# A change to a kernel

A Trainium2 kernel in raw Bass. Each change is traced through the code before it is run; then its result is given, and at the end why.

## The inputs

From the reference program:

~~~python
kernel_name = 'mk_vit_tower_d1_tok_img256_r4_5933b8'
~~~

The reference program's inputs, by name, type and shape:

~~~text
x: float32 [64, 1, 96, 96]
L0_tok_weight: float32 [1600, 64]
L0_tok_bias: float32 [64]
L0_attn_ln1_g: float32 [64]
L0_attn_ln1_b: float32 [64]
L0_attn_qkv_w: float32 [64, 192]
L0_attn_qkv_b: float32 [192]
L0_attn_bias_table: float32 [1023]
L0_attn_scale: float32 []
L0_attn_proj_w: float32 [64, 64]
L0_attn_proj_b: float32 [64]
L0_attn_ln2_g: float32 [64]
L0_attn_ln2_b: float32 [64]
L0_ffn_gate_w: float32 [64, 16]
L0_ffn_gate_b: float32 [16]
L0_ffn_w1: float32 [16, 64, 128]
L0_ffn_w2: float32 [16, 64, 128]
L0_ffn_w3: float32 [16, 128, 64]
~~~

## The kernel

This version passes the check below.

~~~python
from contextlib import ExitStack
import concourse.bass as bass
from concourse import mybir
ALU = mybir.AluOpType
ACT = mybir.ActivationFunctionType
F32 = mybir.dt.float32
F32R = mybir.dt.float32r
U32 = mybir.dt.uint32
AX_X = mybir.AxisListType.X
IMAGES, SIDE = 64, 96
PH, PW, STRIDE = 64, 25, 12
SEQ = (SIDE - PW) // STRIDE + 1
C = 64
COLS = STRIDE * (SEQ - 1) + PW
HCOLS = (COLS + 1) // 2
HSTEP = STRIDE // 2
TAPS = (PW + 1) // 2
TILE_IMAGES = 16
TOK = TILE_IMAGES * SEQ
TILES = IMAGES // TILE_IMAGES
CHUNK = 2
CHUNKS = TILES // CHUNK
CTOK = CHUNK * TOK
ALL = TILES * TOK
MASKED = -1.0e30
EXPERTS, HIDDEN, TOP = 16, 128, 2
GROUP = EXPERTS
EPS = 1e-5
FFN_COLS = 2 * GROUP * HIDDEN + GROUP * C
WARM = 9
FIRST_TAPS, FOLD_TAP = 5, 8
F = (2, 3, 5, 2)
KEEP, KEEP1 = 12, 2
PAIRS = EXPERTS // 2
LOW_ROW = 32
UPS = ([(0, p) for p in range(6)] + [(1, 0), (0, 6), (1, 1), (0, 7)] + [(1, p) for p in range(2, PAIRS)])
SMALL, SMALL_COLS = {}, 0
for _name, _rows, _n in (("tokb", 128, 1), ("ln1_b", C, 1), ("ln1_g", C, 1), ("scale", TOK, 1), ("qkv", C + 1, 3 * C),
                         ("proj", C + 1, C), ("ln2_g", C + 1, C), ("ln2_b", TOK, C), ("rel", TOK, SEQ),
                         ("gate_w", 128, EXPERTS), ("gate_b", 1, EXPERTS)):
    SMALL[_name] = (_rows, SMALL_COLS, _n)
    SMALL_COLS += _n
def vit_tower(nc, img_in, tokw_in, small_in, ffn_in, out):
    with ExitStack() as ctx:
        def sb(name, shape, dt=F32):
            return ctx.enter_context(nc.sbuf_tensor(name, shape, dt))
        def bank(name):
            return ctx.enter_context(nc.psum_tensor(name, [128, 512], F32))
        def two_banks(name):
            return ctx.enter_context(nc.psum_tensor(name, [128, 2, 512], F32))
        def sem(name):
            return ctx.enter_context(nc.semaphore(name))
        ps_up = [two_banks("ps_c"), two_banks("ps_a")]
        ps_c, ps_a = [[pair[:, c, :] for c in range(CHUNKS)] for pair in ps_up]
        ps_b = [bank(f"ps_b{c}") for c in range(CHUNKS)]
        ps_p = bank("ps_p")
        ps_d = bank("ps_d")
        ps_y = ps_d
        ps_o = [ps_p, ps_d]
        img = sb("img", [128, IMAGES, HCOLS])
        tokw = sb("tokw", [128, TAPS, C])
        small = sb("small", [128, SMALL_COLS])
        warm = sb("warm", [128, 512], mybir.dt.bfloat16)
        ident = sb("ident", [128, 128])
        fold2 = sb("fold2", [128, C])
        half_neg = sb("half_neg", [128, TILES])
        lnL = sb("lnL", [C + 1, C + 1])
        wT = sb("wT", [C, 3, C + 1])
        G = sb("G", [C + 1, C + 1])
        projm = sb("projm", [C + 1, 1])
        projX = sb("projX", [C + 1, 2 * C])
        VW = sb("VW", [C + 1, 2 * C])
        relmask = sb("relmask", [TOK, TOK])
        ones_row = sb("ones_row", [1, TOK])
        iota16 = sb("iota16", [TOK, EXPERTS])
        gT = sb("gT", [128, CHUNKS, TOK])
        h0b = sb("h0b", [TOK, TILES, C])
        y = sb("y", [TOK, TILES, C])
        yT = sb("yT", [C + 1, ALL])
        Z = sb("Z", [C + 1, ALL])
        V = sb("V", [TOK + 1, TILES, 2 * C])
        P = sb("P", [TOK, TILES, TOK + 1])
        PT = sb("PT", [TOK + 1, TILES, TOK])
        h1 = sb("h1", [TOK, TILES, C])
        x3 = sb("x3", [TOK, TILES, 2, C])
        xT = sb("xT", [128, ALL])
        stats = sb("stats", [TOK, 3, TILES, 6])
        mv = sb("mv", [TOK, 3, TILES, 2])
        ve = sb("ve", [TOK, 3, TILES])
        rstd = sb("rstd", [TOK, 3, TILES])
        nmax = sb("nmax", [TOK, TILES])
        eps_sum2 = sb("eps_sum2", [TOK, TILES])
        top8 = sb("top8", [TOK, TILES, 8])
        idx8 = sb("idx8", [TOK, TILES, 8], U32)
        gap = sb("gap", [TOK, TILES])
        tnh = sb("tnh", [TOK, TILES])
        wtop = sb("wtop", [TOK, TILES, TOP])
        hot = sb("hot", [TOK, TILES, TOP, EXPERTS])
        disp = sb("disp", [TOK, TILES, EXPERTS])
        dT = sb("dT", [LOW_ROW + EXPERTS, ALL], F32R)
        both = sb("both", [LOW_ROW + EXPERTS, PAIRS, 2, C], F32R)
        xd = sb("xd", [128, PAIRS, ALL])
        w12 = sb("w12", [128, 2, PAIRS, HIDDEN])
        w3 = sb("w3", [128, EXPERTS * C])
        sil = sb("sil", [HIDDEN, PAIRS, 2, ALL])
        hid = sb("hid", [HIDDEN, PAIRS, 2, ALL])
        ysum = sb("ysum", [128, ALL])
        res = sb("res", [TOK, TILES, C])
        def part(name):
            rows, c0, n = SMALL[name]
            return small[0:rows, c0:c0 + n]
        tokb, lnb, g1col, qkvR, projR, g2row, b2row, scale_c, rel_rows, gate_w, gate_row = (
            part(n) for n in ("tokb", "ln1_b", "ln1_g", "qkv", "proj", "ln2_g", "ln2_b", "scale", "rel",
                              "gate_w", "gate_b"))
        def up_weights(i, h, p):
            return w12[h * C:(h + 1) * C, i, p, :]
        def w3_of(e):
            return w3[:, e * C:(e + 1) * C]
        s_tokw, s_tokw2, s_small, s_out = sem("s_tokw"), sem("s_tokw2"), sem("s_small"), sem("s_out")
        s_img = [sem(f"s_img{t}") for t in range(TILES)]
        s_w, s_w3 = [sem("s_w1"), sem("s_w2")], sem("s_w3")
        warm_ready = sem("warm_ready")
        pool_const = sem("pool_const")
        ident_ready = sem("ident_ready")
        mask_ready = sem("mask_ready")
        half_ready = sem("half_ready")
        ones_ready = sem("ones_ready")
        fold_ready = sem("fold_ready")
        lnL_ready = sem("lnL_ready")
        projX_ready = sem("projX_ready")
        wT_psum, wT_ready = sem("wT_psum"), sem("wT_ready")
        GV_psum, GV_ready = sem("GV_psum"), sem("GV_ready")
        conv_done, gelu_done, h0_done = sem("conv_done"), sem("gelu_done"), sem("h0_done")
        ve_ready, rstd_ready = sem("ve_ready"), sem("rstd_ready")
        h0b_ready = sem("h0b_ready")
        y_ready, yT_psum, yT_ready = sem("y_ready"), sem("yT_psum"), sem("yT_ready")
        Z_psum, Z_ready, V_psum, V_ready = sem("Z_psum"), sem("Z_ready"), sem("V_psum"), sem("V_ready")
        score_done, max_ready, exp_done = sem("score_done"), sem("max_ready"), sem("exp_done")
        PT_psum, PT_ready = sem("PT_psum"), sem("PT_ready")
        attn_done, h1_ready, x3_ready = sem("attn_done"), sem("h1_ready"), sem("x3_ready")
        xT_psum, xT_ready = sem("xT_psum"), sem("xT_ready")
        logit_done, gap_ready, tanh_done = sem("logit_done"), sem("gap_ready"), sem("tanh_done")
        disp_ready, dT_psum, dT_high, dT_ready = sem("disp_ready"), sem("dT_psum"), sem("dT_high"), sem("dT_ready")
        both_ready, D_psum, xd_ready = sem("both_ready"), sem("D_psum"), sem("xd_ready")
        gates_up, silu_done = sem("gates_up"), sem("silu_done")
        values_up, hid_ready = sem("values_up"), sem("hid_ready")
        down_done, ysum_ready = sem("down_done"), sem("ysum_ready")
        res_psum, res_ready = sem("res_psum"), sem("res_ready")
        dve_step = sem("dve_step")
        pool_step = sem("pool_step")
        out_dst = out.rearrange("(t i) n d -> (i n) t d", t=TILES)
        block = ctx.enter_context(nc.Block())
        @block.sync
        def _(sp):
            sp.dma_start(tokw[:, 0:FIRST_TAPS, :], tokw_in[:, 0:FIRST_TAPS, :]).then_inc(s_tokw, 16)
            for t in range(TILES):
                b = slice(t * TILE_IMAGES, (t + 1) * TILE_IMAGES)
                sp.dma_start(img[:, b, :], img_in[t]).then_inc(s_img[t], 16)
                if t == CHUNK - 1:
                    sp.dma_start(tokw[:, FIRST_TAPS:TAPS, :], tokw_in[:, FIRST_TAPS:TAPS, :]).then_inc(s_tokw2, 16)
                    sp.dma_start(small[:], small_in).then_inc(s_small, 16)
            for i in range(2):
                for h in range(2):
                    rows, c0 = slice(h * C, (h + 1) * C), (i * EXPERTS + h * PAIRS) * HIDDEN
                    sp.dma_start(w12[rows, i, :, :],
                                 ffn_in[0, rows, c0:c0 + PAIRS * HIDDEN].rearrange("k (p h) -> k p h", p=PAIRS)
                                 ).then_inc(s_w[i], 16)
            sp.dma_start(w3[:], ffn_in[0, :, 2 * EXPERTS * HIDDEN:FFN_COLS]).then_inc(s_w3, 16)
            sp.wait_ge(res_ready, CHUNKS)
            sp.dma_start(out_dst, res[:]).then_inc(s_out, 16)
            sp.wait_ge(s_out, 16)
        @block.gpsimd
        def _(pool):
            n_step = [0]
            def link(ins):
                n_step[0] += 1
                ins.then_inc(pool_step, 1)
                pool.wait_ge(pool_step, n_step[0])
            nc.gpsimd.memset(half_neg[:], -0.5).then_inc(half_ready, 1)
            link(nc.gpsimd.memset(ident[:], 0.0))
            nc.gpsimd.affine_select(out=ident[:], in_=ident[:], compare_op=ALU.not_equal, fill=1.0, base=0,
                                    pattern=[[-1, 128]], channel_multiplier=1).then_inc(ident_ready, 1)
            nc.gpsimd.memset(ones_row[:], 1.0).then_inc(ones_ready, 1)
            pool.wait_ge(s_small, 16)
            rel_b = rel_rows.rearrange("p (a j) -> p a j", a=1).to_broadcast([TOK, TILE_IMAGES, SEQ])
            mask3 = relmask[:].rearrange("p (b j) -> p b j", j=SEQ)
            link(nc.gpsimd.affine_select(out=mask3, in_=rel_b, compare_op=ALU.is_ge, fill=MASKED, base=0,
                                         pattern=[[-SEQ, TILE_IMAGES], [0, SEQ]], channel_multiplier=1))
            nc.gpsimd.affine_select(out=mask3, in_=mask3, compare_op=ALU.is_ge, fill=MASKED, base=SEQ - 1,
                                    pattern=[[SEQ, TILE_IMAGES], [0, SEQ]], channel_multiplier=-1
                                    ).then_inc(mask_ready, 1)
            nc.gpsimd.iota(iota16[:], pattern=[[1, EXPERTS]], base=0, channel_multiplier=0,
                           allow_small_or_imprecise_dtypes=True).then_inc(pool_const, 1)
            def power(k, c, n):
                pool.wait_ge(ve_ready, n)
                t = slice(c * CHUNK, (c + 1) * CHUNK)
                nc.gpsimd.tensor_tensor(rstd[:, k, t], ve[:, k, t], half_neg[0:TOK, t],
                                        ALU.pow).then_inc(rstd_ready, 1)
            for n, (k, c) in enumerate(LN_ORDER):
                power(k, c, n + 1)
        @block.scalar
        def _(act):
            nc.scalar.preload_act_table(ACT.Gelu)
            act.wait_ge(s_small, 16)
            for c in range(CHUNKS):
                act.wait_ge(conv_done, c + 1)
                nc.scalar.activation(gT[:, c, :], ps_a[c][:, 0:TOK], ACT.Gelu, bias=tokb
                                     ).then_inc(gelu_done, 1)
            nc.scalar.preload_act_table(ACT.Exp)
            for c in range(CHUNKS):
                t0 = c * CHUNK
                act.wait_ge(max_ready, c + 1)
                for t in range(CHUNK):
                    nc.scalar.activation(P[:, t0 + t, 0:TOK], ps_c[c][0:TOK, t * TOK:(t + 1) * TOK], ACT.Exp,
                                         bias=nmax[:, t0 + t:t0 + t + 1],
                                         accum_out=P[:, t0 + t, TOK:TOK + 1]).then_inc(exp_done, 1)
                act.wait_ge(V_psum, c + 1)
                nc.scalar.copy(V[0:TOK, t0:t0 + CHUNK, :], ps_b[c][0:TOK, 0:CHUNK * 2 * C].rearrange(
                    "p (t n) -> p t n", t=CHUNK)).then_inc(V_ready, 1)
            nc.scalar.preload_act_table(ACT.Silu)
            for c in range(CHUNKS):
                act.wait_ge(xT_psum, c + 1)
                nc.scalar.copy(xT[:, c * CTOK:(c + 1) * CTOK], ps_b[c][:, 0:CTOK]).then_inc(xT_ready, 1)
            for p in range(PAIRS):
                act.wait_ge(gates_up, p + 1)
                nc.scalar.activation(sil[:, p, :, :], ps_up[slot_of(0, p)][:, :, 0:ALL], ACT.Silu
                                     ).then_inc(silu_done, 1)
                if p == 1:
                    act.wait_ge(gap_ready, 1)
                    nc.scalar.activation(tnh[:], gap[:], ACT.Tanh, scale=0.5).then_inc(tanh_done, 1)
                if p == 3:
                    act.wait_ge(dT_psum, 1)
                    act.wait_ge(both_ready, 3)
                    nc.scalar.copy(dT[0:EXPERTS, :], ps_p[0:EXPERTS, 0:ALL]).then_inc(dT_high, 1)
            act.wait_ge(down_done, 1)
            for c in range(CHUNKS):
                cols = slice(c * CTOK, (c + 1) * CTOK)
                nc.scalar.copy(ysum[:, cols], ps_y[:, cols]).then_inc(ysum_ready, 1)
        @block.vector
        def _(dve):
            n_step = [0]
            def step(*instructions):
                for ins in instructions:
                    n_step[0] += 1
                    ins.then_inc(dve_step, 1)
            def caught_up():
                dve.wait_ge(dve_step, n_step[0])
            def link(*instructions):
                step(*instructions)
                caught_up()
            nc.vector.memset(warm[:], 0.0).then_inc(warm_ready, 1)
            nc.vector.memset(lnL[C:C + 1, 0:C], 0.0).then_inc(lnL_ready, 1)
            nc.vector.memset(lnL[C:C + 1, C:C + 1], 1.0).then_inc(lnL_ready, 1)
            nc.vector.memset(yT[C:C + 1, :], 1.0).then_inc(lnL_ready, 1)
            dve.wait_ge(ident_ready, 1)
            nc.vector.tensor_tensor(fold2[:], ident[:, 0:C], ident[:, C:128], ALU.add).then_inc(fold_ready, 1)
            nc.vector.memset(dT[:].bitcast(F32), 0.0).then_inc(both_ready, 1)
            link(nc.vector.memset(both[:].bitcast(F32), 0.0))
            for r in (0, LOW_ROW):
                one_hot = ident[r:r + EXPERTS, r:r + EXPERTS].rearrange("k (h p a) -> k p h a", h=2, a=1)
                nc.vector.tensor_copy(both[r:r + EXPERTS, :, :, :], one_hot.to_broadcast([EXPERTS, PAIRS, 2, C])
                                      ).then_inc(both_ready, 1)
            dve.wait_ge(s_small, 16)
            nc.vector.tensor_copy(lnL[0:C, C:C + 1], lnb).then_inc(lnL_ready, 1)
            nc.vector.tensor_scalar(lnL[0:C, 0:C], ident[0:C, 0:C], g1col, None, ALU.mult
                                    ).then_inc(lnL_ready, 1)
            link(nc.vector.tensor_reduce(projm[:], projR, AX_X, ALU.add))
            link(nc.vector.tensor_scalar(projm[:], projm[:], 1.0 / C, None, ALU.mult))
            link(nc.vector.tensor_scalar(projX[:, 0:C], projR, projm[:, 0:1], None, ALU.subtract))
            nc.vector.tensor_tensor(projX[:, C:2 * C], projX[:, 0:C], g2row, ALU.mult).then_inc(projX_ready, 1)
            dve.wait_ge(wT_psum, 1)
            nc.vector.tensor_copy(wT[:], ps_p[0:C, 0:3 * (C + 1)].rearrange("p (i n) -> p i n", i=3)
                                  ).then_inc(wT_ready, 1)
            dve.wait_ge(GV_psum, 1)
            nc.vector.tensor_copy(G[:], ps_d[0:C + 1, 0:C + 1]).then_inc(GV_ready, 1)
            nc.vector.tensor_scalar(VW[:], ps_d[0:C + 1, 128:128 + 2 * C], scale_c[0:C + 1, :], None, ALU.mult
                                    ).then_inc(GV_ready, 1)
            nc.vector.tensor_copy(V[TOK:TOK + 1, :, :], projX[C:C + 1, :].rearrange("p (a n) -> p a n", a=1)
                                  .to_broadcast([1, TILES, 2 * C])).then_inc(GV_ready, 1)
            def bn(sources, k, c):
                t0 = c * CHUNK
                link(*[nc.vector.bn_stats(stats[:, k, t0 + t, :], sources[t]) for t in range(CHUNK)])
                link(*[nc.vector.bn_aggr(mv[:, k, t0 + t, :], stats[:, k, t0 + t, :]) for t in range(CHUNK)])
            def normal_stats(k, c, sources, mul, add):
                t0 = c * CHUNK
                bn(sources, k, c)
                nc.vector.tensor_scalar(ve[:, k, t0:t0 + CHUNK], mv[:, k, t0:t0 + CHUNK, 1], mul, add,
                                        ALU.mult, ALU.add).then_inc(ve_ready, 1)
            def h0_of(c):
                return [ps_a[c][0:TOK, 128 + t * C:128 + (t + 1) * C] for t in range(CHUNK)]
            def stats_in(c):
                dve.wait_ge(h0_done, c + 1)
                h0 = h0_of(c)
                normal_stats(0, c, h0, 1.0 + EPS, EPS * EPS)
                for t in range(CHUNK):
                    nc.vector.tensor_tensor(h0b[:, c * CHUNK + t, :], h0[t], b2row, ALU.add).then_inc(h0b_ready, 1)
            def norm_in(c):
                dve.wait_ge(rstd_ready, LN_ORDER.index((0, c)) + 1)
                for t in range(CHUNK):
                    g = c * CHUNK + t
                    nc.vector.tensor_scalar(y[:, g, :], h0_of(c)[t], mv[:, 0, g, 0:1], rstd[:, 0, g:g + 1],
                                            ALU.subtract, ALU.mult).then_inc(y_ready, 1)
            def copy_yT(c):
                dve.wait_ge(yT_psum, c + 1)
                nc.vector.tensor_copy(yT[0:C, c * CTOK:(c + 1) * CTOK], ps_a[c][0:C, 256:256 + CTOK]
                                      ).then_inc(yT_ready, 1)
            def copy_Z(c):
                dve.wait_ge(Z_psum, c + 1)
                nc.vector.tensor_copy(Z[:, c * CTOK:(c + 1) * CTOK], ps_a[c][0:C + 1, 0:CTOK]).then_inc(Z_ready, 1)
            def row_max(c):
                t0 = c * CHUNK
                dve.wait_ge(score_done, c + 1)
                nc.vector.tensor_reduce(nmax[:, t0:t0 + CHUNK],
                                        ps_c[c][0:TOK, 0:CTOK].rearrange("p (t m) -> p t m", t=CHUNK),
                                        AX_X, ALU.max, negate=True).then_inc(max_ready, 1)
            def square_sums(c):
                t = slice(c * CHUNK, (c + 1) * CHUNK)
                dve.wait_ge(exp_done, CHUNK * (c + 1))
                step(nc.vector.scalar_tensor_tensor(eps_sum2[:, t], P[:, t, TOK], EPS, P[:, t, TOK],
                                                    ALU.mult, ALU.mult))
            def copy_PT(c):
                t0 = c * CHUNK
                dve.wait_ge(PT_psum, c + 1)
                nc.vector.tensor_copy(PT[:, t0:t0 + CHUNK, :], ps_a[c][0:TOK + 1, 0:CTOK].rearrange(
                    "p (t m) -> p t m", t=CHUNK)).then_inc(PT_ready, 1)
            def attn_of(c):
                return [ps_o[c][0:TOK, t * 2 * C:t * 2 * C + 2 * C] for t in range(CHUNK)]
            def stats_out(c):
                dve.wait_ge(attn_done, c + 1)
                t0 = c * CHUNK
                bn([v[:, 0:C] for v in attn_of(c)], 1, c)
                nc.vector.tensor_tensor(ve[:, 1, t0:t0 + CHUNK], mv[:, 1, t0:t0 + CHUNK, 1],
                                        eps_sum2[:, t0:t0 + CHUNK], ALU.add).then_inc(ve_ready, 1)
            def residual(c):
                t0 = c * CHUNK
                dve.wait_ge(h0b_ready, CHUNK * (c + 1))
                dve.wait_ge(rstd_ready, LN_ORDER.index((1, c)) + 1)
                step(*[nc.vector.scalar_tensor_tensor(h1[:, t0 + t, :], attn_of(c)[t][:, C:2 * C],
                                                      rstd[:, 1, t0 + t:t0 + t + 1], h0b[:, t0 + t, :],
                                                      ALU.mult, ALU.add) for t in range(CHUNK)])
            def stats_x(c):
                t0 = c * CHUNK
                caught_up()
                normal_stats(2, c, [h1[:, t0 + t, :] for t in range(CHUNK)], 1.0, EPS)
            def norm_x(c):
                dve.wait_ge(rstd_ready, LN_ORDER.index((2, c)) + 1)
                for t in range(CHUNK):
                    g = c * CHUNK + t
                    nc.vector.tensor_scalar(x3[:, g, :, :], h1[:, g:g + 1, :].to_broadcast([TOK, 2, C]),
                                            mv[:, 2, g, 0:1], rstd[:, 2, g:g + 1], ALU.subtract, ALU.mult
                                            ).then_inc(x3_ready, 1)
            stats_in(0)
            norm_in(0)
            copy_yT(0)
            stats_in(1)
            copy_Z(0)
            norm_in(1)
            row_max(0)
            copy_yT(1)
            square_sums(0)
            copy_Z(1)
            copy_PT(0)
            row_max(1)
            stats_out(0)
            square_sums(1)
            copy_PT(1)
            residual(0)
            stats_out(1)
            stats_x(0)
            residual(1)
            stats_x(1)
            norm_x(0)
            norm_x(1)
            def weigh(p):
                dve.wait_ge(D_psum, p + 1)
                nc.vector.tensor_tensor(xd[:, p, :], ps_b[p % 2][:, 0:ALL], xT[:], ALU.mult).then_inc(xd_ready, 1)
            def hidden(p):
                dve.wait_ge(values_up, p + 1)
                dve.wait_ge(silu_done, p + 1)
                nc.vector.tensor_tensor(hid[:, p, :, :], ps_up[slot_of(1, p)][:, :, 0:ALL], sil[:, p, :, :], ALU.mult
                                        ).then_inc(hid_ready, 1)
            dve.wait_ge(logit_done, 1)
            lg = ps_p[0:TOK, 0:TILES * EXPERTS].rearrange("p (t e) -> p t e", t=TILES)
            link(*[nc.vector.max(top8[:, t, :], lg[:, t, :]) for t in range(TILES)])
            nc.vector.tensor_tensor(gap[:], top8[:, :, 0], top8[:, :, 1], ALU.subtract).then_inc(gap_ready, 1)
            link(*[nc.vector.max_index(idx8[:, t, :], top8[:, t, :], lg[:, t, :]) for t in range(TILES)])
            dve.wait_ge(pool_const, 1)
            step(*[nc.vector.tensor_tensor(
                hot[:, :, k, :],
                iota16[:].rearrange("p (a e) -> p a e", a=1).to_broadcast([TOK, TILES, EXPERTS]),
                idx8[:, :, k:k + 1].to_broadcast([TOK, TILES, EXPERTS]), ALU.is_equal) for k in range(TOP)])
            dve.wait_ge(tanh_done, 1)
            link(nc.vector.tensor_scalar(wtop[:, :, 0], tnh[:], 0.5, 0.5, ALU.mult, ALU.add),
                 nc.vector.tensor_scalar(wtop[:, :, 1], tnh[:], -0.5, 0.5, ALU.mult, ALU.add))
            link(*[nc.vector.tensor_tensor(hot[:, :, k, :], hot[:, :, k, :],
                                           wtop[:, :, k:k + 1].to_broadcast([TOK, TILES, EXPERTS]), ALU.mult)
                   for k in range(TOP)])
            nc.vector.tensor_tensor(disp[:], hot[:, :, 0, :], hot[:, :, 1, :], ALU.add).then_inc(disp_ready, 1)
            dve.wait_ge(dT_high, 1)
            nc.vector.tensor_tensor(dT[LOW_ROW:LOW_ROW + EXPERTS, :], ps_p[0:EXPERTS, 0:ALL],
                                    dT[0:EXPERTS, :].bitcast(F32), ALU.subtract).then_inc(dT_ready, 1)
            weigh(0)
            weigh(1)
            weigh(2)
            for p in range(PAIRS):
                hidden(p)
                if p + 3 < PAIRS:
                    weigh(p + 3)
            for c in range(CHUNKS):
                t0 = c * CHUNK
                dve.wait_ge(res_psum, c + 1)
                nc.vector.tensor_tensor(res[:, t0:t0 + CHUNK, :],
                                        ps_c[c][0:TOK, 0:CHUNK * C].rearrange("p (t d) -> p t d", t=CHUNK),
                                        h1[:, t0:t0 + CHUNK, :], ALU.add).then_inc(res_ready, 1)
        @block.tensor
        def _(pe):
            mm = nc.tensor.matmul
            def keep_clock(n, free_bank, columns=512):
                for _ in range(n):
                    mm(free_bank[:, 0:columns], warm[:, 0:128], warm[:, 0:columns], start=True, stop=True)
            pe.wait_ge(warm_ready, 1)
            keep_clock(WARM, ps_b[1])
            def fold_maps():
                pe.wait_ge(lnL_ready, 5)
                for i in range(3):
                    last = mm(ps_p[0:C, i * (C + 1):(i + 1) * (C + 1)], qkvR[:, i * C:(i + 1) * C], lnL[:],
                              start=True, stop=True)
                last.then_inc(wT_psum, 1)
            def join_maps():
                pe.wait_ge(wT_ready, 1)
                pe.wait_ge(projX_ready, 1)
                mm(ps_d[0:C + 1, 0:C + 1], wT[:, 0, :], wT[:, 1, :], start=True, stop=True)
                mm(ps_d[0:C + 1, 128:128 + 2 * C], wT[:, 2, :], projX[0:C, :], start=True, stop=True
                   ).then_inc(GV_psum, 1)
            def conv(c, taps):
                if taps[0] == 0:
                    for t in range(CHUNK):
                        pe.wait_ge(s_img[c * CHUNK + t], 16)
                for j in taps:
                    k = 128 if j < TAPS - 1 else C
                    for t in range(CHUNK):
                        b0 = (c * CHUNK + t) * TILE_IMAGES
                        patch = img[0:k, b0:b0 + TILE_IMAGES, j:j + HSTEP * (SEQ - 1) + 1:HSTEP]
                        last = mm(ps_a[c][t * C:(t + 1) * C, 0:TOK].rearrange("p (b n) -> p b n", n=SEQ),
                                  tokw[0:k, j, :], patch, start=(j == 0), stop=(j == TAPS - 1))
                if taps[-1] == TAPS - 1:
                    last.then_inc(conv_done, 1)
            def to_tokens(c):
                pe.wait_ge(gelu_done, c + 1)
                nc.tensor.transpose(ps_a[c][0:TOK, 128:256], gT[:, c, :], ident[:]).then_inc(h0_done, 1)
            def y_to_T(c):
                pe.wait_ge(y_ready, CHUNK * (c + 1))
                for t in range(CHUNK):
                    last = nc.tensor.transpose(ps_a[c][0:C, 256 + t * TOK:256 + (t + 1) * TOK],
                                               y[:, c * CHUNK + t, :], ident[0:TOK, 0:TOK])
                last.then_inc(yT_psum, 1)
            def project(c):
                cols = slice(c * CTOK, (c + 1) * CTOK)
                pe.wait_ge(yT_ready, c + 1)
                mm(ps_a[c][0:C + 1, 0:CTOK], G[:], yT[:, cols], start=True, stop=True).then_inc(Z_psum, 1)
            def values(c):
                for t in range(CHUNK):
                    tok = slice(c * CTOK + t * TOK, c * CTOK + (t + 1) * TOK)
                    last = mm(ps_b[c][0:TOK, t * 2 * C:(t + 1) * 2 * C], yT[:, tok], VW[:], start=True, stop=True)
                last.then_inc(V_psum, 1)
            def scores(c):
                pe.wait_ge(Z_ready, c + 1)
                for t in range(CHUNK):
                    tok = slice(c * CTOK + t * TOK, c * CTOK + (t + 1) * TOK)
                    last = mm(ps_c[c][0:TOK, t * TOK:(t + 1) * TOK], Z[:, tok], yT[:, tok],
                              start=False, stop=(t == CHUNK - 1), skip_group_check=True)
                last.then_inc(score_done, 1)
            def P_to_T(c):
                pe.wait_ge(exp_done, CHUNK * (c + 1))
                for t in range(CHUNK):
                    last = nc.tensor.transpose(ps_a[c][0:TOK + 1, t * TOK:(t + 1) * TOK], P[:, c * CHUNK + t, :],
                                               ident[0:TOK, 0:TOK])
                last.then_inc(PT_psum, 1)
            def attend(c):
                pe.wait_ge(PT_ready, c + 1)
                pe.wait_ge(V_ready, c + 1)
                for t in range(CHUNK):
                    last = mm(ps_o[c][0:TOK, t * 2 * C:(t + 1) * 2 * C], PT[:, c * CHUNK + t, :],
                              V[:, c * CHUNK + t, :], start=True, stop=True)
                last.then_inc(attn_done, 1)
            def x_to_T(c):
                pe.wait_ge(x3_ready, CHUNK * (c + 1))
                for t in range(CHUNK):
                    last = nc.tensor.transpose(ps_b[c][:, t * TOK:(t + 1) * TOK],
                                               x3[:, c * CHUNK + t, :, :].rearrange("p a d -> p (a d)"),
                                               ident[0:TOK, 0:TOK])
                last.then_inc(xT_psum, 1)
            pe.wait_ge(s_tokw, 16)
            conv(0, range(FIRST_TAPS))
            pe.wait_ge(s_tokw2, 16)
            conv(0, range(FIRST_TAPS, FOLD_TAP))
            fold_maps()
            conv(0, range(FOLD_TAP, TAPS))
            join_maps()
            conv(1, range(3))
            to_tokens(0)
            conv(1, range(3, TAPS))
            pe.wait_ge(GV_ready, 3)
            y_to_T(0)
            to_tokens(1)
            pe.wait_ge(mask_ready, 1)
            for c in range(CHUNKS):
                two = relmask[:].rearrange("p (a m) -> p a m", a=1).to_broadcast([TOK, CHUNK, TOK])
                mm(ps_c[c][0:TOK, 0:CTOK].rearrange("p (t m) -> p t m", t=CHUNK), ident[0:TOK, 0:TOK], two,
                   start=True, stop=False, skip_group_check=True)
            project(0)
            values(0)
            keep_clock(F[0], ps_d, 256)
            scores(0)
            keep_clock(F[1], ps_d, 256)
            y_to_T(1)
            keep_clock(F[2], ps_d, 256)
            project(1)
            P_to_T(0)
            keep_clock(F[3], ps_d, 256)
            scores(1)
            attend(0)
            values(1)
            P_to_T(1)
            attend(1)
            keep_clock(KEEP, ps_c[0])
            x_to_T(0)
            keep_clock(KEEP1, ps_c[0])
            x_to_T(1)
            def logits(c):
                if c == 0:
                    gate_b4 = gate_row.rearrange("p (a e) -> p a e", a=1).to_broadcast([1, TILES, EXPERTS])
                    mm(ps_p[0:TOK, 0:TILES * EXPERTS].rearrange("p (t e) -> p t e", t=TILES), ones_row[:], gate_b4,
                       start=True, stop=False, skip_group_check=True)
                for t in range(c * CHUNK, (c + 1) * CHUNK):
                    last = mm(ps_p[0:TOK, t * EXPERTS:(t + 1) * EXPERTS],
                              xT[0:C, t * TOK:(t + 1) * TOK], gate_w[0:C, :],
                              start=False, stop=(t == TILES - 1), skip_group_check=True)
                if c == CHUNKS - 1:
                    last.then_inc(logit_done, 1)
            def slot_free(i, p):
                k = UPS.index((i, p))
                if k >= 2:
                    was, q = UPS[k - 2]
                    pe.wait_ge(hid_ready if was else silu_done, q + 1)
            def up(i, p, cols=slice(0, ALL)):
                slot_free(i, p)
                if i == 1:
                    pe.wait_ge(xd_ready, p + 1)
                for h in range(2):
                    rows = slice(h * C, (h + 1) * C)
                    last = mm(ps_up[slot_of(i, p)][:, h, cols], up_weights(i, h, p),
                              xT[rows, cols] if i == 0 else xd[rows, p, cols], start=True, stop=True)
                if cols.stop == ALL:
                    last.then_inc(values_up if i else gates_up, 1)
            def down(p):
                pe.wait_ge(hid_ready, p + 1)
                for h in range(2):
                    last = mm(ps_y[h * C:(h + 1) * C, 0:ALL], w3_of(h * PAIRS + p), hid[:, p, h, :],
                              start=(p == 0), stop=(p == PAIRS - 1))
                if p == PAIRS - 1:
                    last.then_inc(down_done, 1)
            def dispatch_to_T():
                pe.wait_ge(disp_ready, 1)
                for t in range(TILES):
                    last = nc.tensor.transpose(ps_p[0:EXPERTS, t * TOK:(t + 1) * TOK], disp[:, t, :],
                                               ident[0:TOK, 0:TOK])
                last.then_inc(dT_psum, 1)
            def spread(p):
                pe.wait_ge(dT_ready, 1)
                if p >= 2:
                    pe.wait_ge(xd_ready, p - 1)
                mm(ps_b[p % 2][:, 0:ALL], both[:, p, :, :].rearrange("k h c -> k (h c)"), dT[:],
                   start=True, stop=True).then_inc(D_psum, 1)
            pe.wait_ge(ones_ready, 1)
            pe.wait_ge(s_w[0], 32)
            for c in range(CHUNKS):
                cols = slice(c * CTOK, (c + 1) * CTOK)
                pe.wait_ge(xT_ready, c + 1)
                logits(c)
                up(0, 0, cols)
            for p in range(1, 5):
                up(0, p)
            dispatch_to_T()
            up(0, 5)
            spread(0)
            spread(1)
            pe.wait_ge(s_w[1], 32)
            up(1, 0)
            spread(2)
            up(0, 6)
            spread(3)
            up(1, 1)
            up(0, 7)
            pe.wait_ge(s_w3, 16)
            for p in range(2, PAIRS, 2):
                for q in (p, p + 1):
                    if q + 2 < PAIRS:
                        spread(q + 2)
                    up(1, q)
                down(p - 2)
                down(p - 1)
            down(PAIRS - 2)
            down(PAIRS - 1)
            pe.wait_ge(fold_ready, 1)
            for c in range(CHUNKS):
                pe.wait_ge(ysum_ready, c + 1)
                for k in range(CHUNK):
                    t = c * CHUNK + k
                    last = mm(ps_c[c][0:TOK, k * C:(k + 1) * C], ysum[:, t * TOK:(t + 1) * TOK], fold2[:],
                              start=True, stop=True)
                last.then_inc(res_psum, 1)
def slot_of(i, p):
    return UPS.index((i, p)) % 2
LN_ORDER = [(0, 0), (0, 1), (1, 0), (1, 1), (2, 0), (2, 1)]
_OUT = (IMAGES, SEQ, C)
def kernel(**inputs):
    import numpy as np
    from concourse import bacc
    from concourse.bass_utils import run_bass_kernel_spmd
    a = {k.replace("L0_", ""): np.asarray(v) for k, v in inputs.items()}
    def by_parity(v):
        odd = np.concatenate([v[..., 1::2], np.zeros_like(v[..., :1])], axis=-1)
        return v[..., 0::2], odd
    rows = a["x"][:, 0, 0:PH, 0:COLS].reshape(TILES, TILE_IMAGES, PH, COLS).transpose(0, 2, 1, 3)
    img = np.concatenate(by_parity(rows), axis=1)
    taps = a["tok_weight"].reshape(PH, PW, C).transpose(0, 2, 1)
    tokw = np.concatenate(by_parity(taps), axis=0).transpose(0, 2, 1)
    table = a["attn_bias_table"]
    rel = np.stack([table[SEQ - 1 - i:2 * SEQ - 1 - i] for i in range(SEQ)])
    pieces = {
        "tokb": np.tile(a["tok_bias"], 2)[:, None],
        "ln1_b": a["attn_ln1_b"][:, None],
        "ln1_g": a["attn_ln1_g"][:, None],
        "scale": np.broadcast_to(a["attn_scale"], (TOK, 1)),
        "qkv": np.concatenate([a["attn_qkv_w"], a["attn_qkv_b"][None]]),
        "proj": np.concatenate([a["attn_proj_w"], a["attn_proj_b"][None]]),
        "ln2_g": np.broadcast_to(a["attn_ln2_g"], (C + 1, C)),
        "ln2_b": np.broadcast_to(a["attn_ln2_b"], (TOK, C)),
        "rel": np.tile(rel, (TILE_IMAGES, 1)),
        "gate_w": np.tile(a["ffn_gate_w"], (2, 1)),
        "gate_b": a["ffn_gate_b"][None],
    }
    small = np.zeros((128, SMALL_COLS), np.float32)
    for name, (n, c0, cols) in SMALL.items():
        small[0:n, c0:c0 + cols] = pieces[name]
    groups = EXPERTS // GROUP
    up = np.stack([a["ffn_w1"], a["ffn_w2"]]).reshape(2, groups, GROUP, C, HIDDEN).transpose(1, 3, 0, 2, 4)
    up = np.tile(up.reshape(groups, C, 2 * GROUP * HIDDEN), (1, 2, 1))
    down = a["ffn_w3"].reshape(groups, GROUP, HIDDEN, C).transpose(0, 2, 1, 3).reshape(groups, HIDDEN, GROUP * C)
    ffn = np.concatenate([up, down], axis=2)
    nc = bacc.Bacc("TRN2", target_bir_lowering=False, num_devices=1)
    arrays, args = {}, []
    for name, v in (("img", img), ("tokw", tokw), ("small", small), ("ffn", ffn)):
        arrays[f"in_{name}"] = np.ascontiguousarray(v)
        args.append(nc.dram_tensor(f"in_{name}", v.shape, F32, kind="ExternalInput").ap())
    args.append(nc.dram_tensor("out_dram", _OUT, F32, kind="ExternalOutput").ap())
    vit_tower(nc, *args)
    r = run_bass_kernel_spmd(nc, [arrays], core_ids=[0])
    return r.results[0]["out_dram"]
~~~

## The check

Each version is built for the chip and then run in the instruction-level simulator with its race detector on. The run must end, and the outputs must be finite and agree with the reference within bounds. A version can fail by a data race, a semaphore race, a deadlock, NaN or inf, wrong values, a read of memory that it has not written, or a refusal by the build. The simulator fills memory that was never written with NaN and refuses most reads of bytes that still belong to an earlier tile. The race detector takes semaphore waits and drains, with what follows from them, as order. Queue order serves between TensorE's matmuls and transposes, except in the row-tile case below; on another engine it does not order a compute instruction's write after an earlier compute instruction's read, whatever the distance. It also counts as data races, when nothing orders them, two engines on one PSUM bank and 32-partition quadrant, reads included; two matmuls from different row tiles of one tiling mode into one bank and quadrant; and two Pool instructions in which different Q7 cores both read or both write the same 16 partitions, the cores being counted from each operand's start partition. A wait on an engine's compute instruction covers its earlier compute instructions. Most reads of SBUF or PSUM bytes last written under another tensor's name are refused, padding included.

## Change 1, to the kernel above

~~~diff
--- before.py
+++ after.py
@@ -30,7 +30,7 @@
 WARM = 9
 FIRST_TAPS, FOLD_TAP = 5, 8
 F = (2, 3, 5, 2)
-KEEP, KEEP1 = 12, 2
+KEEP, KEEP1 = 7, 2
 PAIRS = EXPERTS // 2
 LOW_ROW = 32
 UPS = ([(0, p) for p in range(6)] + [(1, 0), (0, 6), (1, 1), (0, 7)] + [(1, p) for p in range(2, PAIRS)])
@@ -70,6 +70,8 @@
         projm = sb("projm", [C + 1, 1])
         projX = sb("projX", [C + 1, 2 * C])
         VW = sb("VW", [C + 1, 2 * C])
+        pb_row = sb("pb_row", [C + 1, 2 * C])
+        eps_col = sb("eps_col", [128, 1])
         relmask = sb("relmask", [TOK, TOK])
         ones_row = sb("ones_row", [1, TOK])
         iota16 = sb("iota16", [TOK, EXPERTS])
@@ -78,9 +80,9 @@
         y = sb("y", [TOK, TILES, C])
         yT = sb("yT", [C + 1, ALL])
         Z = sb("Z", [C + 1, ALL])
-        V = sb("V", [TOK + 1, TILES, 2 * C])
-        P = sb("P", [TOK, TILES, TOK + 1])
-        PT = sb("PT", [TOK + 1, TILES, TOK])
+        V = sb("V", [TOK, TILES, 2 * C])
+        ones_col = sb("ones_col", [TOK, 1])
+        PT = sb("PT", [TOK, TILES, TOK])
         h1 = sb("h1", [TOK, TILES, C])
         x3 = sb("x3", [TOK, TILES, 2, C])
         xT = sb("xT", [128, ALL])
@@ -90,6 +92,7 @@
         rstd = sb("rstd", [TOK, 3, TILES])
         nmax = sb("nmax", [TOK, TILES])
         eps_sum2 = sb("eps_sum2", [TOK, TILES])
+        lnv = sb("lnv", [TOK, 3, TILES])
         top8 = sb("top8", [TOK, TILES, 8])
         idx8 = sb("idx8", [TOK, TILES, 8], U32)
         gap = sb("gap", [TOK, TILES])
@@ -132,13 +135,15 @@
         GV_psum, GV_ready = sem("GV_psum"), sem("GV_ready")
         conv_done, gelu_done, h0_done = sem("conv_done"), sem("gelu_done"), sem("h0_done")
         ve_ready, rstd_ready = sem("ve_ready"), sem("rstd_ready")
+        eps_ready, ln_rstd_ready = sem("eps_ready"), sem("ln_rstd_ready")
         h0b_ready = sem("h0b_ready")
         y_ready, yT_psum, yT_ready = sem("y_ready"), sem("yT_psum"), sem("yT_ready")
         Z_psum, Z_ready, V_psum, V_ready = sem("Z_psum"), sem("Z_ready"), sem("V_psum"), sem("V_ready")
-        score_done, max_ready, exp_done = sem("score_done"), sem("max_ready"), sem("exp_done")
-        PT_psum, PT_ready = sem("PT_psum"), sem("PT_ready")
+        score_done, max_ready, shifted, exp_done = sem("score_done"), sem("max_ready"), sem("shifted"), sem("exp_done")
+        sums_done = sem("sums_done")
+        var_ready, lnv_step = sem("var_ready"), sem("lnv_step")
         attn_done, h1_ready, x3_ready = sem("attn_done"), sem("h1_ready"), sem("x3_ready")
-        xT_psum, xT_ready = sem("xT_psum"), sem("xT_ready")
+        xT_psum, xT_ready, xT_second = sem("xT_psum"), sem("xT_ready"), sem("xT_second")
         logit_done, gap_ready, tanh_done = sem("logit_done"), sem("gap_ready"), sem("tanh_done")
         disp_ready, dT_psum, dT_high, dT_ready = sem("disp_ready"), sem("dT_psum"), sem("dT_high"), sem("dT_ready")
         both_ready, D_psum, xd_ready = sem("both_ready"), sem("D_psum"), sem("xd_ready")
@@ -181,6 +186,8 @@
             nc.gpsimd.affine_select(out=ident[:], in_=ident[:], compare_op=ALU.not_equal, fill=1.0, base=0,
                                     pattern=[[-1, 128]], channel_multiplier=1).then_inc(ident_ready, 1)
             nc.gpsimd.memset(ones_row[:], 1.0).then_inc(ones_ready, 1)
+            nc.gpsimd.memset(eps_col[:], EPS).then_inc(eps_ready, 1)
+            nc.gpsimd.memset(ones_col[:], 1.0).then_inc(eps_ready, 1)
             pool.wait_ge(s_small, 16)
             rel_b = rel_rows.rearrange("p (a j) -> p a j", a=1).to_broadcast([TOK, TILE_IMAGES, SEQ])
             mask3 = relmask[:].rearrange("p (b j) -> p b j", j=SEQ)
@@ -206,21 +213,49 @@
                 act.wait_ge(conv_done, c + 1)
                 nc.scalar.activation(gT[:, c, :], ps_a[c][:, 0:TOK], ACT.Gelu, bias=tokb
                                      ).then_inc(gelu_done, 1)
-            nc.scalar.preload_act_table(ACT.Exp)
-            for c in range(CHUNKS):
-                t0 = c * CHUNK
-                act.wait_ge(max_ready, c + 1)
-                for t in range(CHUNK):
-                    nc.scalar.activation(P[:, t0 + t, 0:TOK], ps_c[c][0:TOK, t * TOK:(t + 1) * TOK], ACT.Exp,
-                                         bias=nmax[:, t0 + t:t0 + t + 1],
-                                         accum_out=P[:, t0 + t, TOK:TOK + 1]).then_inc(exp_done, 1)
+            nc.scalar.preload_act_table_set("natural_log_exp_and_others")
+            def softmax(c):
+                t0 = c * CHUNK
+                act.wait_ge(shifted, c + 1)
+                nc.scalar.activation(PT[:, t0:t0 + CHUNK, :], ps_a[c][0:TOK, 0:CTOK].rearrange(
+                    "p (t m) -> p t m", t=CHUNK), ACT.Exp).then_inc(exp_done, 1)
+            def copy_V(c):
                 act.wait_ge(V_psum, c + 1)
-                nc.scalar.copy(V[0:TOK, t0:t0 + CHUNK, :], ps_b[c][0:TOK, 0:CHUNK * 2 * C].rearrange(
+                nc.scalar.copy(V[:, c * CHUNK:(c + 1) * CHUNK, :], ps_b[c][0:TOK, 0:CHUNK * 2 * C].rearrange(
                     "p (t n) -> p t n", t=CHUNK)).then_inc(V_ready, 1)
+            n_ln = [0]
+            def ln_linked():
+                act.wait_ge(lnv_step, n_ln[0])
+            def square_sums(c):
+                t0 = c * CHUNK
+                act.wait_ge(sums_done, c + 1)
+                n_ln[0] += 1
+                nc.scalar.activation(eps_sum2[:, t0:t0 + CHUNK], ps_b[c][0:TOK, 0:CHUNK], ACT.Square, scale=EPS ** 0.5
+                                     ).then_inc(lnv_step, 1)
+            def rstd_of(k, c, bias):
+                t0 = c * CHUNK
+                act.wait_ge(var_ready, LN_LATE.index((k, c)) + 1)
+                ln_linked()
+                for t in range(t0, t0 + CHUNK):
+                    n_ln[0] += 1
+                    nc.scalar.activation(lnv[:, k, t:t + 1], mv[:, k, t, 1:2], ACT.Ln, bias=bias(t)
+                                         ).then_inc(lnv_step, 1)
+                ln_linked()
+                nc.scalar.activation(rstd[:, k, t0:t0 + CHUNK], lnv[:, k, t0:t0 + CHUNK], ACT.Exp, scale=-0.5
+                                     ).then_inc(ln_rstd_ready, 1)
+            copy_V(0)
+            softmax(0)
+            copy_V(1)
+            softmax(1)
+            act.wait_ge(eps_ready, 2)
+            for c in range(CHUNKS):
+                square_sums(c)
+                rstd_of(1, c, lambda t: eps_sum2[:, t:t + 1])
+            for c in range(CHUNKS):
+                rstd_of(2, c, lambda t: eps_col[0:TOK, :])
             nc.scalar.preload_act_table(ACT.Silu)
-            for c in range(CHUNKS):
-                act.wait_ge(xT_psum, c + 1)
-                nc.scalar.copy(xT[:, c * CTOK:(c + 1) * CTOK], ps_b[c][:, 0:CTOK]).then_inc(xT_ready, 1)
+            act.wait_ge(xT_psum, 1)
+            nc.scalar.copy(xT[:, 0:CTOK], ps_b[0][:, 0:CTOK]).then_inc(xT_ready, 1)
             for p in range(PAIRS):
                 act.wait_ge(gates_up, p + 1)
                 nc.scalar.activation(sil[:, p, :, :], ps_up[slot_of(0, p)][:, :, 0:ALL], ACT.Silu
@@ -251,6 +286,7 @@
             nc.vector.memset(warm[:], 0.0).then_inc(warm_ready, 1)
             nc.vector.memset(lnL[C:C + 1, 0:C], 0.0).then_inc(lnL_ready, 1)
             nc.vector.memset(lnL[C:C + 1, C:C + 1], 1.0).then_inc(lnL_ready, 1)
+            nc.vector.memset(pb_row[0:C, :], 0.0)
             nc.vector.memset(yT[C:C + 1, :], 1.0).then_inc(lnL_ready, 1)
             dve.wait_ge(ident_ready, 1)
             nc.vector.tensor_tensor(fold2[:], ident[:, 0:C], ident[:, C:128], ALU.add).then_inc(fold_ready, 1)
@@ -268,22 +304,22 @@
             link(nc.vector.tensor_scalar(projm[:], projm[:], 1.0 / C, None, ALU.mult))
             link(nc.vector.tensor_scalar(projX[:, 0:C], projR, projm[:, 0:1], None, ALU.subtract))
             nc.vector.tensor_tensor(projX[:, C:2 * C], projX[:, 0:C], g2row, ALU.mult).then_inc(projX_ready, 1)
+            dve.wait_ge(projX_ready, 1)
+            link(nc.vector.tensor_copy(pb_row[C:C + 1, :], projX[C:C + 1, :]))
             dve.wait_ge(wT_psum, 1)
             nc.vector.tensor_copy(wT[:], ps_p[0:C, 0:3 * (C + 1)].rearrange("p (i n) -> p i n", i=3)
                                   ).then_inc(wT_ready, 1)
             dve.wait_ge(GV_psum, 1)
             nc.vector.tensor_copy(G[:], ps_d[0:C + 1, 0:C + 1]).then_inc(GV_ready, 1)
-            nc.vector.tensor_scalar(VW[:], ps_d[0:C + 1, 128:128 + 2 * C], scale_c[0:C + 1, :], None, ALU.mult
-                                    ).then_inc(GV_ready, 1)
-            nc.vector.tensor_copy(V[TOK:TOK + 1, :, :], projX[C:C + 1, :].rearrange("p (a n) -> p a n", a=1)
-                                  .to_broadcast([1, TILES, 2 * C])).then_inc(GV_ready, 1)
+            nc.vector.scalar_tensor_tensor(VW[:], ps_d[0:C + 1, 128:128 + 2 * C], scale_c[0:C + 1, :], pb_row[:],
+                                           ALU.mult, ALU.add).then_inc(GV_ready, 1)
             def bn(sources, k, c):
                 t0 = c * CHUNK
                 link(*[nc.vector.bn_stats(stats[:, k, t0 + t, :], sources[t]) for t in range(CHUNK)])
-                link(*[nc.vector.bn_aggr(mv[:, k, t0 + t, :], stats[:, k, t0 + t, :]) for t in range(CHUNK)])
+                return [nc.vector.bn_aggr(mv[:, k, t0 + t, :], stats[:, k, t0 + t, :]) for t in range(CHUNK)]
             def normal_stats(k, c, sources, mul, add):
                 t0 = c * CHUNK
-                bn(sources, k, c)
+                link(*bn(sources, k, c))
                 nc.vector.tensor_scalar(ve[:, k, t0:t0 + CHUNK], mv[:, k, t0:t0 + CHUNK, 1], mul, add,
                                         ALU.mult, ALU.add).then_inc(ve_ready, 1)
             def h0_of(c):
@@ -313,37 +349,24 @@
                 nc.vector.tensor_reduce(nmax[:, t0:t0 + CHUNK],
                                         ps_c[c][0:TOK, 0:CTOK].rearrange("p (t m) -> p t m", t=CHUNK),
                                         AX_X, ALU.max, negate=True).then_inc(max_ready, 1)
-            def square_sums(c):
-                t = slice(c * CHUNK, (c + 1) * CHUNK)
-                dve.wait_ge(exp_done, CHUNK * (c + 1))
-                step(nc.vector.scalar_tensor_tensor(eps_sum2[:, t], P[:, t, TOK], EPS, P[:, t, TOK],
-                                                    ALU.mult, ALU.mult))
-            def copy_PT(c):
-                t0 = c * CHUNK
-                dve.wait_ge(PT_psum, c + 1)
-                nc.vector.tensor_copy(PT[:, t0:t0 + CHUNK, :], ps_a[c][0:TOK + 1, 0:CTOK].rearrange(
-                    "p (t m) -> p t m", t=CHUNK)).then_inc(PT_ready, 1)
             def attn_of(c):
                 return [ps_o[c][0:TOK, t * 2 * C:t * 2 * C + 2 * C] for t in range(CHUNK)]
             def stats_out(c):
                 dve.wait_ge(attn_done, c + 1)
-                t0 = c * CHUNK
-                bn([v[:, 0:C] for v in attn_of(c)], 1, c)
-                nc.vector.tensor_tensor(ve[:, 1, t0:t0 + CHUNK], mv[:, 1, t0:t0 + CHUNK, 1],
-                                        eps_sum2[:, t0:t0 + CHUNK], ALU.add).then_inc(ve_ready, 1)
+                bn([v[:, 0:C] for v in attn_of(c)], 1, c)[-1].then_inc(var_ready, 1)
             def residual(c):
                 t0 = c * CHUNK
                 dve.wait_ge(h0b_ready, CHUNK * (c + 1))
-                dve.wait_ge(rstd_ready, LN_ORDER.index((1, c)) + 1)
+                dve.wait_ge(ln_rstd_ready, LN_LATE.index((1, c)) + 1)
                 step(*[nc.vector.scalar_tensor_tensor(h1[:, t0 + t, :], attn_of(c)[t][:, C:2 * C],
                                                       rstd[:, 1, t0 + t:t0 + t + 1], h0b[:, t0 + t, :],
                                                       ALU.mult, ALU.add) for t in range(CHUNK)])
             def stats_x(c):
                 t0 = c * CHUNK
                 caught_up()
-                normal_stats(2, c, [h1[:, t0 + t, :] for t in range(CHUNK)], 1.0, EPS)
+                bn([h1[:, t0 + t, :] for t in range(CHUNK)], 2, c)[-1].then_inc(var_ready, 1)
             def norm_x(c):
-                dve.wait_ge(rstd_ready, LN_ORDER.index((2, c)) + 1)
+                dve.wait_ge(ln_rstd_ready, LN_LATE.index((2, c)) + 1)
                 for t in range(CHUNK):
                     g = c * CHUNK + t
                     nc.vector.tensor_scalar(x3[:, g, :, :], h1[:, g:g + 1, :].to_broadcast([TOK, 2, C]),
@@ -357,13 +380,9 @@
             norm_in(1)
             row_max(0)
             copy_yT(1)
-            square_sums(0)
             copy_Z(1)
-            copy_PT(0)
             row_max(1)
             stats_out(0)
-            square_sums(1)
-            copy_PT(1)
             residual(0)
             stats_out(1)
             stats_x(0)
@@ -371,6 +390,8 @@
             stats_x(1)
             norm_x(0)
             norm_x(1)
+            dve.wait_ge(xT_psum, 2)
+            nc.vector.tensor_copy(xT[:, CTOK:ALL], ps_b[1][:, 0:CTOK]).then_inc(xT_second, 1)
             def weigh(p):
                 dve.wait_ge(D_psum, p + 1)
                 nc.vector.tensor_tensor(xd[:, p, :], ps_b[p % 2][:, 0:ALL], xT[:], ALU.mult).then_inc(xd_ready, 1)
@@ -470,19 +491,32 @@
                     last = mm(ps_c[c][0:TOK, t * TOK:(t + 1) * TOK], Z[:, tok], yT[:, tok],
                               start=False, stop=(t == CHUNK - 1), skip_group_check=True)
                 last.then_inc(score_done, 1)
-            def P_to_T(c):
-                pe.wait_ge(exp_done, CHUNK * (c + 1))
-                for t in range(CHUNK):
-                    last = nc.tensor.transpose(ps_a[c][0:TOK + 1, t * TOK:(t + 1) * TOK], P[:, c * CHUNK + t, :],
-                                               ident[0:TOK, 0:TOK])
-                last.then_inc(PT_psum, 1)
+                two = ident[0:TOK, 0:TOK].rearrange("p (a m) -> p a m", a=1).to_broadcast([TOK, CHUNK, TOK])
+                mm(ps_a[c][0:TOK, 0:CTOK].rearrange("p (t m) -> p t m", t=CHUNK), relmask[:], two,
+                   start=True, stop=False, skip_group_check=True)
+                for t in range(CHUNK):
+                    tok = slice(c * CTOK + t * TOK, c * CTOK + (t + 1) * TOK)
+                    mm(ps_a[c][0:TOK, t * TOK:(t + 1) * TOK], yT[:, tok], Z[:, tok],
+                       start=False, stop=False, skip_group_check=True)
+            def subtract_max(c):
+                pe.wait_ge(max_ready, c + 1)
+                for t in range(CHUNK):
+                    g = c * CHUNK + t
+                    last = mm(ps_a[c][0:TOK, t * TOK:(t + 1) * TOK],
+                              nmax[:, g:g + 1].to_broadcast([TOK, TOK]), ident[0:TOK, 0:TOK],
+                              start=False, stop=(t == CHUNK - 1), skip_group_check=True)
+                last.then_inc(shifted, 1)
             def attend(c):
-                pe.wait_ge(PT_ready, c + 1)
+                pe.wait_ge(exp_done, c + 1)
                 pe.wait_ge(V_ready, c + 1)
+                pe.wait_ge(eps_ready, 2)
                 for t in range(CHUNK):
                     last = mm(ps_o[c][0:TOK, t * 2 * C:(t + 1) * 2 * C], PT[:, c * CHUNK + t, :],
                               V[:, c * CHUNK + t, :], start=True, stop=True)
                 last.then_inc(attn_done, 1)
+                for t in range(CHUNK):
+                    last = mm(ps_b[c][0:TOK, t:t + 1], PT[:, c * CHUNK + t, :], ones_col[:], start=True, stop=True)
+                last.then_inc(sums_done, 1)
             def x_to_T(c):
                 pe.wait_ge(x3_ready, CHUNK * (c + 1))
                 for t in range(CHUNK):
@@ -500,7 +534,7 @@
             conv(1, range(3))
             to_tokens(0)
             conv(1, range(3, TAPS))
-            pe.wait_ge(GV_ready, 3)
+            pe.wait_ge(GV_ready, 2)
             y_to_T(0)
             to_tokens(1)
             pe.wait_ge(mask_ready, 1)
@@ -514,14 +548,14 @@
             scores(0)
             keep_clock(F[1], ps_d, 256)
             y_to_T(1)
+            subtract_max(0)
             keep_clock(F[2], ps_d, 256)
             project(1)
-            P_to_T(0)
+            attend(0)
             keep_clock(F[3], ps_d, 256)
             scores(1)
-            attend(0)
             values(1)
-            P_to_T(1)
+            subtract_max(1)
             attend(1)
             keep_clock(KEEP, ps_c[0])
             x_to_T(0)
@@ -576,7 +610,7 @@
             pe.wait_ge(s_w[0], 32)
             for c in range(CHUNKS):
                 cols = slice(c * CTOK, (c + 1) * CTOK)
-                pe.wait_ge(xT_ready, c + 1)
+                pe.wait_ge(xT_second if c else xT_ready, 1)
                 logits(c)
                 up(0, 0, cols)
             for p in range(1, 5):
@@ -612,7 +646,8 @@
                 last.then_inc(res_psum, 1)
 def slot_of(i, p):
     return UPS.index((i, p)) % 2
-LN_ORDER = [(0, 0), (0, 1), (1, 0), (1, 1), (2, 0), (2, 1)]
+LN_ORDER = [(0, 0), (0, 1)]
+LN_LATE = [(1, 0), (1, 1), (2, 0), (2, 1)]
 _OUT = (IMAGES, SEQ, C)
 def kernel(**inputs):
     import numpy as np
~~~

### Trace

1. Hunks in order.
 - KEEP goes from 12 to 7: only the count of filler matmuls into ps_c[0].
 - New SBUF: pb_row [65,128], eps_col [128,1], ones_col [96,1], lnv [96,3,4]. P is removed; V and PT lose row 96.
 - New semaphores: eps_ready, ln_rstd_ready, shifted, sums_done, var_ready, lnv_step, xT_second. PT_psum and PT_ready go.
 - Pool: two memsets added.
 - ACT: a new table set; softmax reads ps_a[c] into PT; copy_V, square_sums and rstd_of are added; only half of xT is copied here.
 - DVE: pb_row is folded into VW; GV_ready drops to 2; bn returns its aggregates; PT copies and square sums go; the second half of xT is copied here.
 - PE: transposed scores in ps_a, subtract_max, sums in ps_b, attend(0) moved up, new xT waits.
 - LN_ORDER is cut to two entries; LN_LATE has four.

2. Constants. SEQ=71//12+1=6, TOK=96, TILES=4, CTOK=192, ALL=384. A [96,192] fp32 score tile is 768 bytes per partition, inside a 2 KiB bank. SBUF shrinks by P's 1552 bytes per partition and grows by about 580.

3. Is pb_row written before VW reads it? Rows 0:64 come from the unsemaphored `memset(pb_row[0:C, :], 0.0)`. The later `link(nc.vector.memset(both...))` waits on a later DVE instruction, which covers it. Row 64 is copied under `link`, after `dve.wait_ge(projX_ready, 1)`; columns 0:64 of projX were linked earlier. The copy starts at partition 64 on both sides. The VW instruction has one PSUM tensor input, one SBUF tensor and an SBUF scalar, all starting at partition 0; the Trainium skill's PSUM page allows one PSUM tensor input. Legal.

4. Value of that fold: V previously had a 97th row holding projX row 64, weighted by the sum of P. Now row 64 of VW, met by yT's ones row, adds that bias to each token's V. The sum over m of P(V+pb) is the same number, and pb is added after the scale, as before unscaled. GV_ready gets two increments and PE waits for 2, so both DVE reads of ps_d are over before `keep_clock(F[0], ps_d, 256)`.

5. Transposed scores. ps_c rows are queries: Z^T yT + relmask. ps_a gets `relmask[:]` stationary against repeated ident, giving relmask^T, then yT^T Z: keys by queries. subtract_max has nmax broadcast as stationary and ident moving: out[m,n]=nmax[n], the negated maximum of query n. PT is thus exp(score-max) in exactly the layout attend needs as lhsT. Masked entries are near -1e30, and exp gives 0.

6. Does anything clear ps_a[0]'s bits between the first `start=True` and subtract_max(0)? PE issues filler into ps_d and y_to_T(1) into ps_a[1], another bank. For c=1, values(1) goes to ps_b[1]. The accumulation survives. The start=True matmul covers columns 0:192 and partitions 0:96, all three quadrants later added into.

7. Readers of ps_a[0] when the transposed scores begin: `pe.wait_ge(Z_ready, c + 1)` covers copy_Z(0) and all earlier DVE reads of h0 and yT there. Gelu's read ended before to_tokens(0). For c=1, Z_ready 2 covers stats_in(1), norm_in(1), copy_yT(1), copy_Z(1). Meanwhile row_max reads ps_c[c], a different bank. ACT reads ps_a[c] only after `shifted`, and PE next writes the ps_a pair in up(0,1), after attend(1) waited exp_done 2.

8. Rows of ps_c: row_max(0) may run while PE writes ps_a[0]; ps_c[0] is next written by keep_clock(KEEP), after max_ready 2. up(0,0) also follows that. No ACT reader of scores remains in ps_c, so dropping the old exp read leaves no missing wait.

9. ps_b traffic. values(0) writes ps_b[0] and copy_V(0) reads it. attend(0) waits V_ready 1 before the sums overwrite columns 0 and 1. square_sums(0) waits sums_done 1. Can x_to_T(0) overwrite it too early? x3_ready 2 needs norm_x(0), which waits ln_rstd_ready 3; ACT posts that after both square_sums. For ps_b[1]: values(1), V_psum 2, copy_V(1), V_ready 2, attend(1), sums_done 2, then x_to_T(1). Each one-column sum uses start=True: its second clear removes bits, not the data already written in column 0.

10. Deadlock walk. ACT: copy_V(0), softmax(0) needs shifted 1, from subtract_max(0), needing max_ready 1. DVE reaches row_max(0) after norm_in(1), whose inputs PE issued earlier. DVE then waits yT_psum 2, and y_to_T(1) precedes subtract_max(0) on PE. project(1) follows and feeds copy_Z(1); attend(0) needs exp_done 1 from softmax(0). scores(1) gives row_max(1), max_ready 2, subtract_max(1), softmax(1). copy_V(1) waits values(1), issued before subtract_max(1). Nothing is circular here.

11. Late norms. DVE posts var_ready in the order stats_out(0), stats_out(1), stats_x(0), stats_x(1): values 1 to 4, matching LN_LATE. residual(0) needs ln_rstd_ready 1, from square_sums(0) and rstd_of(1,0), needing var_ready 1 already posted. rstd_of(1,1) needs var_ready 2, which DVE reaches after residual(0). stats_x(0) posts 3 before residual(1), which waits ln_rstd_ready 2. norm_x(0) and norm_x(1) wait 3 and 4. It completes.

12. Does ACT see the first bn_aggr, which has no increment? Only `[-1]` increments, but a wait on a DVE instruction covers the earlier one. Does norm_x see mv on its own engine? var_ready to ACT to ln_rstd_ready back to DVE orders it. stats_x keeps `caught_up()` for h1, and bn_stats stays linked before aggregation.

13. ACT on itself: lnv_step is 1 after square_sums(0), 3 after two Ln; ln_linked waits 1, then 3. At c=1: 4, then 6. For k=2: 6 then 8, 8 then 10. Each wait is the full total so far by one engine, so no ambiguous increments. eps_sum2=(sum·sqrt(EPS))²=EPS·sum², and exp(-0.5·ln(var+eps)) is the reciprocal root. The Trainium skill's ScalarE page lists `natural_log_exp_and_others` as holding both exp and ln, and cheap functions as fillers. eps_col and ones_col are covered by eps_ready 2 on ACT and on PE.

14. Pool power now covers only k=0; its waits ve_ready 1, 2 match the two normal_stats. rstd k=1,2 bytes are written by ACT only. The new Pool memsets all start at partition 0 in separate tensors, so core ownership agrees.

15. xT halves. ACT writes columns 0:192 after xT_psum 1; DVE writes 192:384 after xT_psum 2. PE waits xT_ready 1, then xT_second 1, before later ups. weigh reads all of xT: ACT's half and DVE's own copy come back through PE's waits and D_psum. spread(0) and spread(1) rewrite ps_b after those waits as well.

16. ps_p and ps_d: attend(0) writes ps_p after wT_ready; logits rewrite it after xT_ready, hence after residual(0). ps_d filler F[3] precedes attend(1); residual(1) finishes long before down. No fault appears. The riskiest access is the sums written into ps_b[c] over values; `pe.wait_ge(V_ready, c + 1)` closes it in front and the x3_ready chain behind. What remains is whether the builder accepts the broadcast stationary operand and the table-set call; no printed line speaks against either. A pass is forecast.

Verdict before the run: it passes the check (chance of passing: 86 in 100).

### Result

The version passed the check. It also gave the right result on a Trainium2 chip.

## Why change 1 passed

A near version failed with a data race:

~~~text
PsumBankConflict: PSUM bank conflict (core 0): DVE READ(ps_c) and the earlier PE WRITE(ps_c) both use PSUM bank 0, partitions 0-31, and nothing orders them: the earlier instruction is PE instruction #83 and engine DVE is only synchronized with PE instructions through #81.
Prior Instruction I-444 :  PE Matmult out=[dt.float32@ps_c_set+288:[[1024, 96], [1, 96]]] in=[dt.float32@Z_set+96:[[384, 65], [1, 96]], dt.float32@yT_set+96:[[384, 65], [1, 96]]] start_tensor_calc=False stop_tensor_calc=False tile_size=(128, 128) tile_position=(0, 0) 
[cut]
~~~

From that version to this one (the hunks that bear on the fault; 7 others are left out):

~~~diff
--- before.py
+++ after.py
@@ -217,9 +218,9 @@
                 t0 = c * CHUNK
                 act.wait_ge(shifted, c + 1)
-                nc.scalar.activation(PT[:, t0:t0 + CHUNK, :], ps_c[c][0:TOK, CTOK:2 * CTOK].rearrange(
+                nc.scalar.activation(PT[:, t0:t0 + CHUNK, :], ps_a[c][0:TOK, 0:CTOK].rearrange(
                     "p (t m) -> p t m", t=CHUNK), ACT.Exp).then_inc(exp_done, 1)
             def copy_V(c):
                 act.wait_ge(V_psum, c + 1)
-                nc.scalar.copy(V[:, c * CHUNK:(c + 1) * CHUNK, 0:2 * C], ps_b[c][0:TOK, 0:CHUNK * 2 * C].rearrange(
+                nc.scalar.copy(V[:, c * CHUNK:(c + 1) * CHUNK, :], ps_b[c][0:TOK, 0:CHUNK * 2 * C].rearrange(
                     "p (t n) -> p t n", t=CHUNK)).then_inc(V_ready, 1)
             n_ln = [0]
@@ -492,7 +492,10 @@
                               start=False, stop=(t == CHUNK - 1), skip_group_check=True)
                 last.then_inc(score_done, 1)
+                two = ident[0:TOK, 0:TOK].rearrange("p (a m) -> p a m", a=1).to_broadcast([TOK, CHUNK, TOK])
+                mm(ps_a[c][0:TOK, 0:CTOK].rearrange("p (t m) -> p t m", t=CHUNK), relmask[:], two,
+                   start=True, stop=False, skip_group_check=True)
                 for t in range(CHUNK):
                     tok = slice(c * CTOK + t * TOK, c * CTOK + (t + 1) * TOK)
-                    mm(ps_c[c][0:TOK, CTOK + t * TOK:CTOK + (t + 1) * TOK], yT[:, tok], Z[:, tok],
+                    mm(ps_a[c][0:TOK, t * TOK:(t + 1) * TOK], yT[:, tok], Z[:, tok],
                        start=False, stop=False, skip_group_check=True)
             def subtract_max(c):
@@ -500,5 +503,5 @@
                 for t in range(CHUNK):
                     g = c * CHUNK + t
-                    last = mm(ps_c[c][0:TOK, CTOK + t * TOK:CTOK + (t + 1) * TOK],
+                    last = mm(ps_a[c][0:TOK, t * TOK:(t + 1) * TOK],
                               nmax[:, g:g + 1].to_broadcast([TOK, TOK]), ident[0:TOK, 0:TOK],
                               start=False, stop=(t == CHUNK - 1), skip_group_check=True)
@@ -536,7 +542,4 @@
                 two = relmask[:].rearrange("p (a m) -> p a m", a=1).to_broadcast([TOK, CHUNK, TOK])
                 mm(ps_c[c][0:TOK, 0:CTOK].rearrange("p (t m) -> p t m", t=CHUNK), ident[0:TOK, 0:TOK], two,
-                   start=True, stop=False, skip_group_check=True)
-                two = ident[0:TOK, 0:TOK].rearrange("p (a m) -> p a m", a=1).to_broadcast([TOK, CHUNK, TOK])
-                mm(ps_c[c][0:TOK, CTOK:2 * CTOK].rearrange("p (t m) -> p t m", t=CHUNK), relmask[:], two,
                    start=True, stop=False, skip_group_check=True)
             project(0)
~~~

The riskiest place is the group of matmuls that `scores(c)` issues after `last.then_inc(score_done, 1)`. That increment releases `row_max(c)`, in which DVE reads `ps_c[c]`. PE then goes on, with no further wait, to the transposed scores. They are safe because they go to `ps_a[c]`, another bank, behind `pe.wait_ge(Z_ready, c + 1)`. That wait covers `copy_Z(c)` and, with it, DVE's earlier reads of `ps_a[c]`.

The near version put these matmuls at `ps_c[c][0:TOK, CTOK + t * TOK:CTOK + (t + 1) * TOK]`. Its message names a PE write at `ps_c_set+288`, and 192 + 96 = 288, so it is the c=0, t=1 transposed matmul. DVE was synchronized through PE #81 and the write is #83, which fits two matmuls issued after the score_done one. The DVE read is likely `row_max(0)`, since the message names only `ps_c`.

The columns are disjoint, but the deciding rule goes by bank and 32-partition quadrant. The check states it, the message applies it, and the Trainium skill's PSUM page says the same of the hardware. Moving the `relmask[:]` start matmul into `scores` also puts its `start=True` after DVE's earlier reads of `ps_a[c]`.

The trace in hindsight. Step 7 decided it: the Z_ready wait clears the earlier readers of ps_a[c], and row_max reads "a different bank". Step 6 shows that the accumulation there survives until subtract_max. Recounted: Z_ready 1 and 2, lnv_step 1, 3, 4, 6, 8, 10, and ln_rstd_ready 1 to 4 all agree with the code. Step 16 left open whether the builder accepts the broadcast stationary operand and the table-set call. The simulator pass settles that for the build, and the right result on the chip settles it there.

To carry over. When matmuls are added after the one whose increment releases a reader on another engine, and nothing orders them after that reader, check that they write another PSUM bank or quadrant than that reader uses, since disjoint columns of one bank do not help. Then check that a wait covers the earlier readers of the bank they move to.
